# A change to a kernel

A Trainium2 kernel in Tile. Each change is traced through the code before it is run; then its result is given, and at the end why.

## The inputs

From the reference program:

~~~python
kernel_name = 'mk_gnn_preln_d4_gnn_r8_9f9e7b'
~~~

The reference program's inputs, by name, type and shape:

~~~text
x: float32 [512, 512]
src: int32 [16384]
dst: int32 [16384]
L0_gnn_Wq: float32 [512, 512]
L0_gnn_bq: float32 [512]
L0_gnn_Wk: float32 [512, 512]
L0_gnn_bk: float32 [512]
L0_gnn_Wv: float32 [512, 512]
L0_gnn_bv: float32 [512]
L0_gnn_Wo: float32 [512, 512]
L0_gnn_bo: float32 [512]
L0_gnn_W1: float32 [512, 1024]
L0_gnn_b1: float32 [1024]
L0_gnn_W2: float32 [1024, 512]
L0_gnn_b2: float32 [512]
L0_gnn_g1: float32 [512]
L0_gnn_be1: float32 [512]
L0_gnn_g2: float32 [512]
L0_gnn_be2: float32 [512]
L1_gnn_wc: float32 [512, 512]
L1_gnn_wn: float32 [512, 512]
L1_gnn_bias: float32 [512]
L2_gnn_gate_W: float32 [512, 4]
L2_gnn_gate_b: float32 [4]
L2_gnn_Wl: float32 [4, 2, 512, 512]
L2_gnn_bl: float32 [4, 2, 512]
L2_gnn_Wr: float32 [4, 2, 512, 512]
L3_gnn_W: float32 [512, 512]
L3_gnn_b: float32 [512]
~~~

## The kernel

This version passes the check below. Parts that the changes do not touch are left out, as marked.

~~~python
from contextlib import ExitStack
import concourse.bass as bass
import concourse.tile as tile
from concourse import mybir
from concourse.masks import make_identity
from concourse._compat import with_exitstack
F32 = mybir.dt.float32
F16 = mybir.dt.float16
BF16 = mybir.dt.bfloat16
R = mybir.dt.float32r
I32 = mybir.dt.int32
AF = mybir.ActivationFunctionType
ALU = mybir.AluOpType
AX = mybir.AxisListType
PSUM = bass.MemoryType.PSUM
P = 128
N = 512
D = 512
E = 16384
NB = N // P
KB = D // P
H = 8
HD = D // H
FF = 2 * D
FB = FF // P
NX = 4
NCH = E // P
EPS = 1e-5
DIGIT = 3
M = N // 2
FAR = 2.0 ** 13
LEAST = 2.0 ** -64
# ... lines 33 to 37 left out
):
    nc = tc.nc
    const = ctx.enter_context(tc.tile_pool(name="const", bufs=1))
    wpool = ctx.enter_context(tc.tile_pool(name="wpool", bufs=5))
    bcp = ctx.enter_context(tc.tile_pool(name="bcp", bufs=6))
    small = ctx.enter_context(tc.tile_pool(name="small", bufs=4))
    rows = ctx.enter_context(tc.tile_pool(name="rows", bufs=2))
    ps_mm = tc.alloc_tile_pool(name="ps_mm", bufs=2, space=PSUM)
    ps_lo = tc.alloc_tile_pool(name="ps_lo", bufs=2, space=PSUM)
    ps_sc = tc.alloc_tile_pool(name="ps_sc", bufs=1, space=PSUM)
    banks = [(ps_mm, "mm"), (ps_mm, "mm"), (ps_lo, "lo")]
    taken = [0]
    def bank(name):
        pool, tag = banks[taken[0] % len(banks)]
        taken[0] += 1
        return pool.tile([P, 512], F32, tag=tag, name=name)
    nc.scalar.preload_act_table_set("natural_log_exp_and_others")
    sd_i = const.tile([P, 2, NCH], I32, name="sd_i")
    xs = const.tile([P, NB, D], F32, name="xs")
    nc.sync.dma_start(sd_i[:, 0, :], src.rearrange("(p c) -> p c", p=P))
    nc.scalar.dma_start(sd_i[:, 1, :], dst.rearrange("(p c) -> p c", p=P))
    nc.sync.dma_start(xs[:, 0, :], x[0:P, :])
    nc.scalar.dma_start(xs[:, 1, :], x[P:2 * P, :])
    vec_r = const.tile([40, P], F32, name="vec_r")
    BQ, BK, B1, BL, G1, BE1 = 0, 4, 8, 16, 32, 36
    def load_vecs():
        at = 0
        for v in (bq, bk, b1, *(bl[e, 0] for e in range(NX)), g1, be1):
            n = v.shape[0] // P
            nc.sync.dma_start(vec_r[at:at + n, :], v.rearrange("(r c) -> r c", c=P))
            at += n
        assert at == 40
    def load_w(ap, name, q=nc.sync):
        t = wpool.tile([P, KB, 512], F32, tag="w", name=name)
        q.dma_start(t, ap.rearrange("(k p) f -> p k f", p=P))
        return t
    def load_bc(v, name):
        t = bcp.tile([P, 512], F32, tag="bc", name=name)
        nc.sync.dma_start(t, bass.AP(tensor=v.tensor, offset=v.offset, ap=[[0, P], [1, 512]]))
        return t
    wk = load_w(Wk, "wk")
    wq = load_w(Wq, "wq", nc.scalar)
    for b in (2, 3):
        nc.sync.dma_start(xs[:, b, :], x[b * P:(b + 1) * P, :])
    load_vecs()
    wv = load_w(Wv, "wv")
    bv_b = load_bc(bv, "bv_b")
    gw = const.tile([P, KB, NX], F32, name="gw")
    nc.sync.dma_start(gw, gate_W.rearrange("(k p) e -> p k e", p=P))
    gb = const.tile([P, NX], F32, name="gb")
# ... lines 88 to 94 left out
    ones = const.tile([P, 1], F32, name="ones")
    nc.vector.memset(ones, 1.0)
    iota_h = const.tile([P, M], F16, name="iota_h")
    iota8 = const.tile([P, P, 8], F16, name="iota8")
    with tc.tile_pool(name="iotap", bufs=1) as iotap:
        iota8_i = iotap.tile([P, P, 8], I32, name="iota8_i")
        nc.gpsimd.iota(iota8_i, pattern=[[1, P], [0, 8]], base=0, channel_multiplier=0)
        nc.vector.tensor_copy(iota8, iota8_i)
        iota_i = iotap.tile([P, M], I32, name="iota_i")
        nc.gpsimd.iota(iota_i, pattern=[[1, M]], base=0, channel_multiplier=0)
        nc.gpsimd.tensor_copy(iota_h, iota_i)
    ident = const.tile([P, P], F32, name="ident")
    make_identity(nc, ident)
    minus_r = const.tile([P, P], R, name="minus_r")
    nc.vector.tensor_scalar(minus_r, ident, -1.0, None, op0=ALU.mult)
    ones_f = const.tile([P, P], F32, name="ones_f")
    nc.vector.memset(ones_f, 1.0)
    ones_r = const.tile([P, P], R, name="ones_r")
    nc.vector.tensor_copy(ones_r, ones_f)
    tri_i = const.tile([P, NX, NX], I32, name="tri_i")
    nc.gpsimd.iota(tri_i, pattern=[[1, NX], [-1, NX]], base=0, channel_multiplier=0)
    tri = const.tile([P, NX, NX], F32, name="tri")
    nc.vector.tensor_scalar(tri, tri_i, 0.0, None, op0=ALU.is_gt)
    h = const.tile([P, NB, D], F32, name="h")
    hT = const.tile([P, KB, N], F32, name="hT")
    def rsqrt_begin(ve, n, name):
        lv = small.tile([P, n], F32, tag=f"lv{n}", name=f"lv_{name}")
        nc.scalar.activation(lv, ve, AF.Ln)
        r0 = small.tile([P, n], F32, tag=f"r0{n}", name=f"r0_{name}")
        nc.scalar.activation(r0, lv, AF.Exp, scale=-0.5)
        return ve, r0, n, name
    def rsqrt_end(ve, r0, n, name):
        t = small.tile([P, n], F32, tag=f"nt{n}", name=f"nt_{name}")
        nc.vector.tensor_mul(t, r0, r0)
        nc.vector.tensor_mul(t, t, ve)
        nc.vector.tensor_scalar(t, t, -0.5, 1.5, op0=ALU.mult, op1=ALU.add)
        rs = small.tile([P, n], F32, tag=f"rs{n}", name=f"rs_{name}")
        nc.vector.tensor_mul(rs, t, r0)
        return rs
    def stats_begin(some, name):
        n = len(some)
        mv = small.tile([P, n, 2], F32, tag=f"mv{n}", name=f"mv_{name}")
        for i, row in enumerate(some):
            st = small.tile([P, 6], F32, tag="st", name=f"st_{name}_{i}")
            nc.vector.bn_stats(st, row)
            nc.vector.bn_aggr(mv[:, i, :], st)
        ve = small.tile([P, n], F32, tag=f"ve{n}", name=f"ve_{name}")
        nc.vector.tensor_scalar(ve, mv[:, :, 1], EPS, None, op0=ALU.add)
        return mv, rsqrt_begin(ve, n, name)
    def stats_end(begun):
        return begun[0], rsqrt_end(*begun[1])
    def stats(some, name):
        return stats_end(stats_begin(some, name))
    def norm_relu_begin(blocks, name):
        mv, begun = stats_begin([xs[:, b, :] for b in blocks], f"{name}{blocks[0]}")
        ts = []
        for i, b in enumerate(blocks):
            t = rows.tile([P, D], F32, tag="r0", name=f"nr_{name}{b}")
            nc.vector.tensor_scalar(t, xs[:, b, :], mv[:, i, 0:1], 0.0, op0=ALU.subtract, op1=ALU.max)
            ts.append(t)
        return ts, begun
    def norm_relu_end(blocks, name, begun, first=None):
        rs = rsqrt_end(*begun[1])
        for i, b in enumerate(blocks):
            nc.scalar.activation(h[:, b, :], begun[0][i], AF.Copy, scale=rs[:, i:i + 1])
            if first is not None:
                nc.scalar.activation(first, begun[0][i], AF.Copy, scale=rs[:, i:i + 1])
    def norm_relu(blocks, name, first=None):
        norm_relu_end(blocks, name, norm_relu_begin(blocks, name), first)
    def turn(dst_t, src_t, b, name):
        p = bank(f"tp_{name}{b}")
        for k in range(KB):
            nc.tensor.transpose(p[:, k * P:(k + 1) * P], src_t[:, b, k * P:(k + 1) * P], ident)
        nc.scalar.copy(dst_t[:, :, b * P:(b + 1) * P], p.rearrange("p (k n) -> p k n", k=KB))
    def mm(p, pairs):
        for i, (a, c) in enumerate(pairs):
            nc.tensor.matmul(p, a, c, start=(i == 0), stop=(i == len(pairs) - 1))
    def blk(t, k, j):
        return t[:, k, j * P:(j + 1) * P]
    vecs = const.tile([P, 40], F32, name="vecs")
    ffp = tc.alloc_tile_pool(name="ffp", bufs=1)
    att = tc.alloc_tile_pool(name="att", bufs=1)
    qT = att.tile([P, KB, N], F32, name="qT")
    kT = att.tile([P, KB, N], F32, name="kT")
    v = att.tile([P, NB, D], F32, name="v")
    none = att.tile([P, NB, N], F32, name="none")
    deg = const.tile([P, NB + 2], F32, name="deg")
    sq = const.tile([P, 2 * NB], F32, name="sq")
    deg_p = ctx.enter_context(tc.tile_pool(name="deg_p", bufs=1, side="right", reuse_waits="tile"))
    C = deg_p.tile([P, NB, N], R, name="C")
    ideg_b = deg_p.tile([P, N], F32, name="ideg_b")
    cnt = deg_p.tile([P, NB], F32, name="cnt")
    ct_p = tc.alloc_tile_pool(name="ct_p", bufs=1, side="right")
    CT = ct_p.tile([P, NB, N], R, name="CT")
    W = N // 2
    LEFT, RIGHT = slice(0, W), slice(W, N)
    def first_norm(blocks, begun):
        mv, rs = stats_end(begun)
        nb = small.tile([P, 2], F32, tag="nb", name=f"nb{blocks[0]}")
        nc.vector.scalar_tensor_tensor(nb, mv[:, :, 0], -1.0, rs, op0=ALU.mult, op1=ALU.mult)
        for i, b in enumerate(blocks):
            nc.scalar.activation(h[:, b, :], xs[:, b, :], AF.Relu, bias=nb[:, i:i + 1], scale=rs[:, i:i + 1])
    def project_mm(w, off, j, cols):
        p = bank(f"pqk{off}_{j}_{cols.start}")[:, :W]
        mm(p, [(blk(w, k, j), hT[:, k, cols]) for k in range(KB)])
        return p
    def project_out(p, t, off, j, cols):
        nc.scalar.activation(t[:, j, cols], p, AF.Identity, bias=vecs[:, off + j:off + j + 1])
    def project(w, t, off, j, cols):
        project_out(project_mm(w, off, j, cols), t, off, j, cols)
    AHEAD = 12
    cps = ps_lo.tile([P, M], F32, tag="lo", name="cps")
    ohp = tc.alloc_tile_pool(name="ohp", bufs=8)
    ohd = {}
    by_act = {}
    def row_act(c):
        if c < NCH and c % 16 in (5, 10, 15):
            dist = ohp.tile([P, M], F16, tag="dist", bufs=2, name=f"dist{c}")
            nc.scalar.activation(dist, iota_h, AF.Abs, bias=nsrc[:, c:c + 1])
            by_act[c] = ohp.tile([P, M], BF16, tag="oha", bufs=5, name=f"oha{c}")
            nc.scalar.activation(by_act[c], dist, AF.Relu, bias=dw_f[:, c:c + 1], scale=ndw[:, c:c + 1])
    def count(c):
        if c % 8 == 0:
            ohd[0] = ohp.tile([P, P, 8], F16, tag="ohd", bufs=3, name=f"ohd{c}")
            nc.vector.tensor_tensor(ohd[0], iota8, dlow_h[:, None, c:c + 8].to_broadcast([P, P, 8]), op=ALU.is_equal)
        if c in by_act:
            ohs = by_act.pop(c)
        else:
            ohs = ohp.tile([P, M], BF16, tag="ohs", name=f"ohs{c}")
            nc.vector.tensor_scalar(ohs, iota_h, src_f[:, c:c + 1], dw_f[:, c:c + 1],
                                    op0=ALU.is_equal, op1=ALU.mult)
        nc.tensor.matmul(cps, ohd[0][:, :, c % 8], ohs, start=(c == 0), stop=(c == NCH - 1))
    def turn_vecs():
        pv = bank("pv")
        nc.tensor.transpose(pv[:, :40], vec_r, ident[:40, :40])
        nc.scalar.copy(vecs, pv[:, :40])
    def place(i):
        hf, b = divmod(i, NB)
        return hf, b, slice(hf * W, (hf + 1) * W)
    psc, sm, far, rz, aps = {}, {}, {}, {}, {}
    def scores(i):
        hf, b, cols = place(i)
        psc[i] = ps_sc.tile([P, H, W], F32, tag="sc", name=f"psc{i}")
        for j in range(KB):
            for g in range(2):
                o = g * HD
                nc.tensor.matmul(psc[i][:, 4 * g + j, :], kT[o:o + HD, j, b * P:(b + 1) * P], qT[o:o + HD, j, cols],
                                 start=(j % 2 == 0), stop=True, skip_group_check=True)
    def maximum(i):
        hf, b, cols = place(i)
        if i == 0:
            m = rows.tile([P, D], F32, tag="r1", name="m0")[:, :W]
        else:
            m = soft.tile([P, W], F32, tag="m", name=f"m{i}")
        nc.vector.tensor_reduce(m, psc[i].rearrange("p h n -> p n h"), axis=AX.X, op=ALU.max)
        sm[i] = (soft.tile([P, H, W], F32, tag="s", bufs=3, name=f"s{i}"), m)
    def maximum_far(i):
        hf, b, cols = place(i)
        far[i] = soft.tile([P, W], R, tag="mr", name=f"mr{i}")
        nc.vector.tensor_add(far[i], sm[i][1], none[:, b, cols])
    def minus_max(i):
        for g in range(H // 2):
            nc.tensor.matmul(psc[i][:, 2 * g:2 * g + 2, :], minus_r, far[i][:, None, :].to_broadcast([P, 2, W]),
                             start=False, stop=True, skip_group_check=True)
    def exponent(i):
        s, m = sm[i]
        for g in (slice(0, 4), slice(4, 8)):
            nc.scalar.activation(s[:, g, :], psc[i][:, g, :], AF.Exp, scale=1.0 / 8.0)
    def squares(i):
        _, m = sm[i]
        nc.scalar.activation(m, m, AF.Square, accum_out=sq[:, i:i + 1])
    def total(i):
        s, _ = sm[i]
        za = soft.tile([P, 4, W], F32, tag="za", bufs=2, name=f"za{i}")
        nc.vector.tensor_add(za, s[:, 0:4, :], s[:, 4:8, :])
        nc.vector.tensor_add(za[:, 0:2, :], za[:, 0:2, :], za[:, 2:4, :])
        z = za[:, 2, :]
        nc.vector.scalar_tensor_tensor(z, za[:, 0, :], H * LEAST, za[:, 1, :], op0=ALU.max, op1=ALU.add)
        r = soft.tile([P, 1, W], F32, tag="r", name=f"r{i}")
        nc.scalar.activation(r[:, 0, :], z, AF.Ln)
        nc.scalar.activation(r[:, 0, :], r[:, 0, :], AF.Exp, scale=-1.0)
        rz[i] = (z, r)
    def weight(i):
        z, r = rz[i]
        nc.vector.scalar_tensor_tensor(z, z, -1.0, r[:, 0, :], op0=ALU.mult, op1=ALU.mult)
        nc.vector.scalar_tensor_tensor(r[:, 0, :], z, 2.0, r[:, 0, :], op0=ALU.add, op1=ALU.mult)
        rz[i] = r
    def spread(i):
        s, _ = sm[i]
        nc.vector.scalar_tensor_tensor(s, s, LEAST, rz[i].to_broadcast([P, H, W]), op0=ALU.max, op1=ALU.mult)
    def gather(i):
        hf, b, cols = place(i)
        s, _ = sm[i]
        if b == 0:
            aps[hf] = [ps_lo.tile([P, 2, W], F32, tag="lo", name=f"aps{hf}_{k}") for k in range(2)]
        for j in range(KB):
            for g in range(2):
                o = g * HD
                nc.tensor.matmul(aps[hf][j // 2][o:o + HD, j % 2, :], v[:, b, (2 * j + g) * HD:(2 * j + g + 1) * HD],
                                 s[:, 4 * g + j, :], start=(b == 0 and j % 2 == 0), stop=(b == NB - 1),
                                 skip_group_check=True)
    def v_mm(b, p=None, ks=range(KB)):
        p = bank(f"pv{b}") if p is None else p
        for k in ks:
            nc.tensor.matmul(p, blk(hT, k, b), wv[:, k, :], start=(k == 0), stop=(k == KB - 1))
        return p
    def v_add(b, p):
        nc.vector.tensor_add(v[:, b, :], p, bv_b)
    def add_bo(b):
        nc.vector.tensor_add(h[:, b, :], h[:, b, :], bo_b)
    def heads_out(hf):
        for k in range(2):
            nc.scalar.copy(qT[:, 2 * k:2 * k + 2, hf * W:(hf + 1) * W], aps[hf][k])
    def wo_mm(b, p, ks):
        for k in ks:
            nc.tensor.matmul(p, blk(qT, k, b), wo[:, k, :], start=(k == 0), stop=(k == KB - 1))
    def residual(p, b, name):
        y = rows.tile([P, D], F32, tag="r0", name=f"{name}{b}")
        nc.vector.tensor_add(y, p, h[:, b, :])
        return y
    def count_turn(b):
        p = bank(f"pc{b}")
        for j in range(NB):
            nc.tensor.transpose(p[:, j * P:(j + 1) * P], blk(CT, j, b).bitcast(F32), ident)
        return lambda: nc.scalar.activation(C[:, b, :], p, AF.Copy, accum_out=cnt[:, b:b + 1])
    def norm1(b, y, mv, rs, i=0):
        nc.vector.tensor_scalar(h[:, b, :], y, mv[:, i, 0:1], rs[:, i:i + 1], op0=ALU.subtract, op1=ALU.mult)
    def turn1(hf):
        ps = [bank(f"tp_h1_{hf}_{i}").rearrange("p (k n) -> p k n", k=2) for i in range(2)]
        for i in range(2):
            for k in range(KB):
                nc.tensor.transpose(ps[k // 2][:, k % 2, i * P:(i + 1) * P], h[:, 2 * hf + i, k * P:(k + 1) * P], ident)
        for k in range(KB):
            nc.scalar.activation(hT[:, k, hf * W:(hf + 1) * W], ps[k // 2][:, k % 2, :], AF.Identity,
                                 bias=vecs[:, BE1 + k:BE1 + k + 1], scale=vecs[:, G1 + k:G1 + k + 1])
    def affine1(b):
        nc.vector.tensor_mul(h[:, b, :], h[:, b, :], g1_b)
        nc.vector.tensor_add(h[:, b, :], h[:, b, :], be1_b)
    ffT = {}
    def ff_up_mm(hf, f):
        if f == 0:
            ffT[hf] = ffp.tile([P, FB, W], F32, tag="ffT", name=f"ffT{hf}")
        p = bank(f"pff{hf}_{f}").rearrange("p (i n) -> p i n", i=2)
        for i in range(2):
            mm(p[:, i, :], [(blk(w1[f // 4], k, (f + i) % 4), hT[:, k, hf * W:(hf + 1) * W]) for k in range(KB)])
        return p
    def ff_up_out(hf, f, p):
        for i in range(2):
            nc.scalar.activation(ffT[hf][:, f + i, :], p[:, i, :], AF.Relu,
                                 bias=vecs[:, B1 + f + i:B1 + f + i + 1])
    def ff_up(hf, f):
        ff_up_out(hf, f, ff_up_mm(hf, f))
    def ff_down(b, p, fs):
        c = (b % 2) * P
        for f in fs:
            nc.tensor.matmul(p, ffT[b // 2][:, f, c:c + P], w2[f // 4][:, f % 4, :], start=(f == 0), stop=(f == FB - 1))
    def norm2_a(b, y):
        mv, begun = stats_begin([y], f"l2_{b}")
        t = rows.tile([P, D], F32, tag="r1", name=f"t2_{b}")
        nc.vector.scalar_tensor_tensor(t, y, mv[:, 0, 0:1], g2_b, op0=ALU.subtract, op1=ALU.mult)
        return t, begun
    def norm2_b(b, t, begun):
        rs = rsqrt_end(*begun)
        nc.vector.scalar_tensor_tensor(xs[:, b, :], t, rs, xs[:, b, :], op0=ALU.mult, op1=ALU.add)
        return norm_relu_begin((b,), "n1_")
    def norm2_c(b, begun):
        norm_relu_end((b,), "n1_", begun)
    def add_be2(b):
        nc.vector.tensor_add(xs[:, b, :], xs[:, b, :], be2_b)
    top = const.tile([P, 1], F32, name="top")
    def digits(b):
        di = soft.tile([P, 2, M], I32, tag="di", bufs=4, name=f"di{b}")
        for g in range(2):
            at = DIGIT * (2 * b + g)
            if 2 * b + g < 2 * NB - 1:
                nc.vector.tensor_scalar(di[:, g, :], vi, at, (1 << DIGIT) - 1,
                                        op0=ALU.logical_shift_right, op1=ALU.bitwise_and)
            else:
                nc.vector.tensor_scalar(di[:, g, :], vi, at, None, op0=ALU.logical_shift_right)
                nc.vector.tensor_reduce(top, di[:, g, :], axis=AX.X, op=ALU.max)
                nc.vector.tensor_scalar(deg[:, NB:NB + 1], top, float(1 << DIGIT), float(4 * E),
                                        op0=ALU.is_ge, op1=ALU.mult)
        di = di.rearrange("p g n -> p (g n)")
        nc.vector.tensor_scalar(none[:, b, :], di, 0.0, FAR, op0=ALU.is_equal, op1=ALU.mult)
        return lambda: nc.scalar.activation(CT[:, b, :], di, AF.Copy, accum_out=deg[:, b:b + 1])
    def score_check():
        most = const.tile([P, 1], F32, name="most")
        nc.vector.tensor_reduce(most, sq, axis=AX.X, op=ALU.max)
        nc.vector.tensor_scalar(deg[:, NB + 1:NB + 2], most, 2.0 ** 34, float(4 * E), op0=ALU.is_ge, op1=ALU.mult)
    def check_mm():
        pall = bank("pall")
        nc.tensor.matmul(pall[:1, :NB + 2], ones, deg, start=True, stop=True)
        return pall
    def check_out(pall):
        total = const.tile([1, 1], F32, name="total")
        nc.vector.tensor_reduce(total, pall[:1, :NB + 2], axis=AX.X, op=ALU.add)
        nc.vector.tensor_scalar(flag, total, float(E), None, op0=ALU.not_equal)
    ET = mybir.EngineType
    with tc.manual_schedule(engines={ET.PE, ET.DVE, ET.Activation}):
        pk = {}
        first = [(wk, kT, BK, j, LEFT) if i == 0 else (wq, qT, BQ, j, LEFT) for j in range(KB) for i in range(2)]
        first += [(wk, kT, BK, j, RIGHT) for j in range(2)]
        slow_i = const.tile([P, NCH], I32, name="slow_i")
        nc.vector.tensor_scalar(slow_i, sd_i[:, 0, :], M - 1, None, op0=ALU.bitwise_and)
        src_f = const.tile([P, NCH], F32, name="src_f")
        nc.vector.tensor_copy(src_f, slow_i)
        dlow_i = const.tile([P, NCH], I32, name="dlow_i")
        nc.vector.tensor_scalar(dlow_i, sd_i[:, 1, :], P - 1, None, op0=ALU.bitwise_and)
        dlow_h = const.tile([P, NCH], F16, name="dlow_h")
        nc.vector.tensor_copy(dlow_h, dlow_i)
        shi = const.tile([P, NCH], I32, name="shi")
        nc.vector.tensor_scalar(shi, sd_i[:, 0, :], 8, None, op0=ALU.logical_shift_right)
        dw_i = const.tile([P, NCH], I32, name="dw_i")
# ... lines 408 to 412 left out
        nsrc = const.tile([P, NCH], F32, name="nsrc")
        nc.vector.tensor_scalar(nsrc, src_f, -1.0, None, op0=ALU.mult)
        ndw = const.tile([P, NCH], F32, name="ndw")
        nc.vector.tensor_scalar(ndw, dw_f, -1.0, None, op0=ALU.mult)
        for c in range(NCH):
            if c == 3:
                begun = stats_begin([xs[:, b, :] for b in (0, 1)], "n0_0")
                for i in range(c, AHEAD + c):
                    row_act(i)
            if c == 6:
                first_norm((0, 1), begun)
            if c in (11, 13):
                turn(hT, h, (c - 11) // 2, "h0_")
            if c == 16:
                begun = stats_begin([xs[:, b, :] for b in (2, 3)], "n0_2")
            if c == 19:
                turn_vecs()
            if c == 20:
                first_norm((2, 3), begun)
            if c in (27, 30):
                turn(hT, h, 2 + (c - 27) // 3, "h0_")
            i, at = divmod(c - 17, 9)
            if 0 <= i < len(first):
                w, t, off, j, cols = first[i]
                if at == 0:
                    pk[i] = project_mm(w, off, j, cols)
                elif at == 5:
                    project_out(pk[i], t, off, j, cols)
            if c == NCH - 8:
                scores(0)
            if c >= 3:
                row_act(c + AHEAD)
            count(c)
        ohp.release()
        soft = tc.alloc_tile_pool(name="soft", bufs=2, reuse_waits="tile")
        vi = soft.tile([P, M], I32, tag="vi", bufs=1, name="vi")
        banks[:] = [(ps_mm, "mm")]
        maximum(0)
        pk = [project_mm(wk, BK, j, RIGHT) for j in (3, 2)]
# ... lines 452 to 456 left out
        project_out(pk[0], kT, BK, 3, RIGHT)
# ... lines 458 to 460 left out
        project_out(pk[1], kT, BK, 2, RIGHT)
# ... lines 462 to 479 left out
        p = project_mm(wq, BQ, 2, RIGHT)
        project_out(p, qT, BQ, 2, RIGHT)
# ... lines 482 to 484 left out
        p = project_mm(wq, BQ, 3, RIGHT)
# ... lines 486 to 489 left out
        project_out(p, qT, BQ, 3, RIGHT)
        exponent(2)
        weight(1)
        spread(1)
        p = project_mm(wq, BQ, 0, RIGHT)
        project_out(p, qT, BQ, 0, RIGHT)
        scores(3)
        total(2)
        p = project_mm(wq, BQ, 1, RIGHT)
        project_out(p, qT, BQ, 1, RIGHT)
        gather(1)
        maximum(3)
# ... lines 502 to 535 left out
        ys = [residual(pw[0], 0, "y")]
        st = [stats_begin(ys[:1], "l1_0")]
        wo_mm(1, pw[1], range(KB))
        spread(4)
        rs = [stats_end(st[0])]
        ys.append(residual(pw[1], 1, "y"))
        st.append(stats_begin(ys[1:], "l1_1"))
        scores(6)
        gather(4)
# ... lines 545 to 572 left out
        ps_x = tc.alloc_tile_pool(name="ps_x", bufs=4, space=PSUM, reuse_waits="tile")
# ... lines 574 to 604 left out
        y = residual(pw[0], 2, "y")
        st = stats_begin([y], "l1_2")
        n1 = norm2_b(0, *a2)
        norm1(2, y, *stats_end(st))
        y = residual(pw[1], 3, "y")
        st = stats_begin([y], "l1_3")
        norm2_c(0, n1)
        norm1(3, y, *stats_end(st))
# ... lines 613 to 632 left out
        ideg = const.tile([P, NB], F32, name="ideg")
        icnt = const.tile([P, NB], F32, name="icnt")
        nanf = const.tile([P, NB], F32, name="nanf")
        nc.vector.tensor_scalar(ideg, deg[:, :NB], 1.0, None, op0=ALU.max)
        nc.vector.reciprocal(ideg, ideg)
        isd1 = const.tile([P, NB], F32, name="isd1")
        nc.vector.tensor_scalar(isd1, deg[:, :NB], 1.0, None, op0=ALU.add)
        rs4 = rsqrt_end(*rsqrt_begin(isd1, NB, "isd"))
        isd = const.tile([P, NB], F32, name="isd")
# ... lines 642 to 648 left out
        banks[:] = [(ps_mm, "mm")]
        turn(hT, h, 0, "h2_")
        turn(hT, h, 1, "h2_")
        banks[:] = [(ps_x, "x")]
        p2, p3 = bank("pf22"), bank("pf23")
# ... lines 654 to 664 left out
    ps = tc.alloc_tile_pool(name="ps", bufs=8, space=PSUM, reuse_waits="tile")
    banks[:] = [(ps, "ps")]
    ffp.release()
    def split_hi(hi, lo, full):
        nc.scalar.copy(hi, full)
        return lambda: nc.vector.tensor_sub(lo, full, hi.bitcast(F32))
    def split(hi, lo, full):
        split_hi(hi, lo, full)()
    main = ctx.enter_context(tc.tile_pool(name="main", bufs=1, reuse_waits="tile"))
    two = ctx.enter_context(tc.tile_pool(name="two", bufs=2, reuse_waits="tile"))
    ws = ctx.enter_context(tc.tile_pool(name="ws", bufs=4, reuse_waits="tile"))
    uu = ctx.enter_context(tc.tile_pool(name="uu", bufs=6, reuse_waits="tile"))
    def quarter(t, a, b):
        return t[:, 2 * a:2 * a + 2, W * b:W * (b + 1)]
    def left_steps(t, s, keep=None):
        a11, a12, a21, a22 = (quarter(t, j, i) for i in range(2) for j in range(2))
        last = a21 if keep is None else keep
        return (a11, a12, s[:, 2], a22, s[:, 0], s[:, 1], last), [
            lambda: nc.vector.tensor_add(s[:, 0], a21, a22),
            lambda: nc.vector.tensor_sub(s[:, 1], s[:, 0], a11),
            lambda: nc.vector.tensor_sub(last, a11, a21),
            lambda: nc.vector.tensor_sub(s[:, 2], a12, s[:, 1])]
    def right_steps(t, s, keep=None):
        b11, b12, b21, b22 = (quarter(t, i, j) for i in range(2) for j in range(2))
        last = b12 if keep is None else keep
        return (b11, b21, b22, s[:, 2], s[:, 0], s[:, 1], last), [
            lambda: nc.vector.tensor_sub(s[:, 0], b12, b11),
            lambda: nc.vector.tensor_sub(s[:, 1], b22, s[:, 0]),
            lambda: nc.vector.tensor_sub(last, b22, b12),
            lambda: nc.vector.tensor_sub(s[:, 2], b21, s[:, 1])]
    def all_of(factors, steps):
        for step in steps:
            step()
        return factors
    def left_sums(*a):
        return all_of(*left_steps(*a))
    def right_sums(*a):
        return all_of(*right_steps(*a))
    def halves(name):
        return bank(name).rearrange("p (m n) -> p m n", m=2)
    def product(p, i, some, fresh=False):
        for m in range(2):
            for l, r in some:
                for k in range(2):
                    nc.tensor.matmul(p[:, m, :], l[i][:, k, m * P:(m + 1) * P], r[i][:, k, :], start=fresh,
                                     stop=(k == 1), skip_group_check=True)
                    fresh = False
    def plus(x, p, y=None):
        t = uu.tile([P, 2, W], F32, tag="u", name="u_sum") if y is None else y
        nc.vector.tensor_add(t, p, x)
        return t
    def seven(name, terms, first, result):
        pa, pb, pc = (halves(f"{name}_{i}") for i in "abc")
        for t in range(len(terms)):
            for p, i in ((pa, 0), (pb, 5), (pc, 4)):
                product(p, i, terms[t:t + 1], t == 0)
        left, right = first(pa)
        u2 = plus(right, pb, None)
        product(pb, 6, terms)
# ... lines 724 to 731 left out
    def sums_tile(name):
        return ws.tile([P, 3, 2, W], F32, tag="ws", name=f"ws_{name}")
    def weights0(e):
        l = []
        for nm, src_w in (("wr0", Wr), ("wl0", Wl)):
            w = load_w(src_w[e, 0], f"{nm}_{e}")
            l.append(left_sums(w, sums_tile(f"{nm}_{e}")))
        return l
    wcs, wns = load_w(wc, "wcs"), load_w(wn, "wns")
    bias1_b = load_bc(bias1, "bias1_b")
    pair = main.tile([P, 2, NB, D], F32, tag="pair", name="pair")
    beta = pair.bitcast(R)
    hs = main.tile([P, 2, NB, D], R, tag="hs", name="hs")
    def beta_quarter(i, j, value):
        return split_hi(*(beta[:, g, 2 * i:2 * i + 2, j * W:(j + 1) * W] for g in range(2)), value)
    def add_bias1(b):
        nc.vector.tensor_add(xs[:, b, :], xs[:, b, :], bias1_b)
    def alpha_mm(b):
        p = bank(f"pal{b}")
        mm(p, [(blk(hT, k, b), wcs[:, k, :]) for k in range(KB)])
        return lambda: nc.vector.tensor_add(xs[:, b, :], p, xs[:, b, :])
    def gamma_mm(b, p=None, some=range(NB)):
        p = bank(f"psu{b}") if p is None else p
        for j in some:
            for i in range(2):
                nc.tensor.matmul(p, blk(CT, j, b), beta[:, i, j, :], start=(j == 0 and i == 0),
                                 stop=(j == NB - 1 and i == 1))
        return lambda: nc.vector.scalar_tensor_tensor(xs[:, b, :], p, icnt[:, b:b + 1], xs[:, b, :],
                                                      op0=ALU.mult, op1=ALU.add)
    def gamma_begin(b):
        return norm_relu_begin((b,), "n2_")
    def gamma_end(b, begun):
        norm_relu_end((b,), "n2_", begun, hs[:, 0, b, :])
    def hs_low(b):
        nc.vector.tensor_sub(hs[:, 1, b, :], h[:, b, :], hs[:, 0, b, :].bitcast(F32))
    def turn_pe(b):
        p = bank(f"tp_h3_{b}")
        for k in range(KB):
            nc.tensor.transpose(p[:, k * P:(k + 1) * P], h[:, b, k * P:(k + 1) * P], ident)
        return lambda: nc.scalar.copy(hT[:, :, b * P:(b + 1) * P], p.rearrange("p (k n) -> p k n", k=KB))
    def gates_mm(b):
        mm(pg[:, b * NX:(b + 1) * NX], [(blk(hT, k, b), gw[:, k, :]) for k in range(KB)])
    def around_mm(b):
        for k in range(KB):
            for i in range(2):
                nc.tensor.matmul(pag[k], blk(hs[:, i, :, :], b, k), C[:, b, :], start=(b == 0 and i == 0),
                                 stop=(b == NB - 1 and i == 1))
    with tc.manual_schedule(engines={ET.PE, ET.DVE, ET.Activation}):
        RB, rb = right_steps(wns, sums_tile("wns"))
        ub, last = (uu.tile([P, 2, W], F32, tag="u", name=n) for n in ("u_first", "u_last"))
        L, ls = left_steps(hT, sums_tile("hT"), last)
        B = [(L, RB)]
# ... lines 784 to 876 left out
        spair = main.tile([P, 2, NB, D], F32, tag="pair", name="sums")
        sums = spair.rearrange("p g s (k n) -> p g s k n", k=2)
        agT = main.tile([P, KB, N], F32, tag="agT", name="agT")
        XR = [right_sums(hT, sums[:, 0, 0:3], sums[:, 0, 3])]
# ... lines 881 to 885 left out
    te_p = ctx.enter_context(tc.tile_pool(name="te_p", bufs=1, side="right", reuse_waits="tile"))
    def copied(p):
        t = uu.tile([P, 2, W], F32, tag="u", name="u_first")
        nc.scalar.copy(t, p)
        return t, t
    eTs = {}
    def weights1(e):
        wl = load_w(Wl[e, 1], f"wl1_{e}")
        wr = load_w(Wr[e, 1], f"wr1_{e}")
        b = load_bc(bl[e, 1], f"bl_b{e}")
        l = right_sums(wl, sums_tile(f"wl1_{e}"))
        r = right_sums(wr, sums_tile(f"wr1_{e}")) if e < NX - 1 else wr
        return l, r, b
    def hidden(e, ws0):
        eT = two.tile([P, KB, N], F32, tag="eT", name=f"eT{e}")
        def result(i, j, value):
            v = value(None)
            for m in range(2):
                o = BL + e * KB + 2 * i + m
                nc.scalar.activation(eT[:, 2 * i + m, j * W:(j + 1) * W], v[:, m, :], AF.Relu, bias=vecs[:, o:o + 1])
        seven(f"pe{e}", [(ws0[0], XR[0]), (ws0[1], XR[1])], copied, result)
        eTs[e] = eT
    def gates():
        lg = main.tile([P, NB, NX], F32, name="lg")
        nc.vector.tensor_add(lg, pg[:, :NB * NX].rearrange("p (b e) -> p b e", e=NX),
                             gb[:, None, :].to_broadcast([P, NB, NX]))
        rank = main.tile([P, NB, NX], F32, name="rank")
        for b in range(NB):
            lj = lg[:, b, None, :].to_broadcast([P, NX, NX])
            li = lg[:, b, :, None].to_broadcast([P, NX, NX])
            ra = small.tile([P, NX, NX], F32, tag="ra", name=f"ra{b}")
            rb = small.tile([P, NX, NX], F32, tag="rb", name=f"rb{b}")
# ... lines 918 to 922 left out
        gt = main.tile([P, NB, NX], F32, name="gt")
        g4 = main.tile([P, NB], F32, name="g4")
# ... lines 925 to 927 left out
        z4 = main.tile([P, NB], F32, name="z4")
# ... lines 929 to 933 left out
    def close(e, b, t, zz, gt):
        q = bank(f"pq{e}_{b}")
        mm(q, [(blk(C, a, b), zz[:, i, a, :]) for a in range(NB) for i in range(2)])
        nc.vector.scalar_tensor_tensor(t, q, ideg[:, b:b + 1], t, op0=ALU.mult, op1=ALU.add)
        r = rows.tile([P, D], F32, tag="r1", name=f"re{e}_{b}")
        nc.scalar.activation(r, t, AF.Relu, scale=gt[:, b, e:e + 1])
        nc.vector.tensor_add(xs[:, b, :], xs[:, b, :], r)
    scratch = h.rearrange("p s (k n) -> p s k n", k=2)
    def outer(e, w, gt):
        wl, wr, bl_b = w
        eT = eTs[e]
        L = left_sums(eT, scratch[:, 0:3], scratch[:, 3])
        zz = main.tile([P, 2, NB, D], R, tag="hs", name=f"zz{e}")
        def result_z(i, j, value):
            v = value(None)
            hi, lo = (zz[:, g, 2 * i:2 * i + 2, j * W:(j + 1) * W] for g in range(2))
            split(hi, lo, v)
        seven(f"pz{e}", [(L, wl)], copied, result_z)
        te = te_p.tile([P, NB, D], F32, tag="te", name=f"te{e}")
        if e < NX - 1:
            bias = [bl_b[:, None, j * W:(j + 1) * W].to_broadcast([P, 2, W]) for j in range(2)]
            def first_o(p):
                ts = []
                for j in range(2):
                    t = uu.tile([P, 2, W], F32, tag="u", name=f"u_b{e}_{j}")
                    nc.vector.tensor_add(t, p, bias[j])
                    ts.append(t)
                return ts
            def result_o(i, j, value):
                t = te[:, 2 * i:2 * i + 2, j * W:(j + 1) * W]
                if (i, j) == (0, 0):
                    nc.vector.tensor_add(t, value(None), bias[0])
                else:
                    value(t)
# ... lines 968 to 980 left out
    def weighted(b, w3, b3_b, gs):
        p = bank(f"ph{b}")
        mm(p, [(blk(hT, k, b), w3[:, k, :]) for k in range(KB)])
        t = rows.tile([P, D], F32, tag="r0", name=f"th{b}")
        nc.vector.tensor_add(t, p, b3_b)
        gg = rows.tile([P, D], F32, tag="r1", name=f"gg{b}")
        nc.scalar.activation(gs[:, 0, b, :], t, AF.Copy, scale=isd[:, b:b + 1])
        nc.scalar.activation(gg, t, AF.Copy, scale=isd[:, b:b + 1])
        nc.vector.tensor_sub(gs[:, 1, b, :], gg, gs[:, 0, b, :].bitcast(F32))
    def sums_of(p, b, some, gs):
        for c in some:
            for i in range(2):
                nc.tensor.matmul(p, blk(C, c, b), gs[:, i, c, :], start=(c == 0 and i == 0),
                                 stop=(c == NB - 1 and i == 1))
    def out_of(p, b, parts):
        r = rows.tile([P, D], F32, tag="r1", name=f"rm{b}")
        o = uu.tile([P, 2, W], F32, tag="u", name=f"o{b}").rearrange("p m n -> p (m n)")
        n = D // parts
        for i in range(parts):
            c = slice(i * n, (i + 1) * n)
            nc.scalar.activation(r[:, c], p[:, c], AF.Relu, scale=isd[:, b:b + 1])
            nc.vector.tensor_add(o[:, c], r[:, c], xs[:, b, c])
            q = (nc.sync, nc.scalar)[i]
            q.dma_start(out[b * P:(b + 1) * P, c], o[:, c])
    with tc.manual_schedule(engines={ET.PE}):
# ... lines 1006 to 1022 left out
        gs = main.tile([P, 2, NB, D], R, tag="hs", name="gs")
# ... lines 1024 to 1047 left out
):
    nc = tc.nc
    const = ctx.enter_context(tc.tile_pool(name="const", bufs=1))
    wpool = ctx.enter_context(tc.tile_pool(name="wpool", bufs=5))
    bcp = ctx.enter_context(tc.tile_pool(name="bcp", bufs=6))
    ohp = ctx.enter_context(tc.tile_pool(name="ohp", bufs=8))
    small = ctx.enter_context(tc.tile_pool(name="small", bufs=4))
    rows = ctx.enter_context(tc.tile_pool(name="rows", bufs=3))
    ps_acc = ctx.enter_context(tc.tile_pool(name="ps_acc", bufs=4, space=PSUM))
    ps = ctx.enter_context(tc.tile_pool(name="ps", bufs=4, space=PSUM))
    def bank(name):
        return ps.tile([P, 512], F32, tag="ps", name=name)
    sd_i = const.tile([P, 2, NCH], I32, name="sd_i")
    nc.sync.dma_start(sd_i[:, 0, :], src.rearrange("(p c) -> p c", p=P))
    nc.sync.dma_start(sd_i[:, 1, :], dst.rearrange("(p c) -> p c", p=P))
    xs = const.tile([P, NB, D], F32, name="xs")
    for b in range(NB):
        nc.sync.dma_start(xs[:, b, :], x[b * P:(b + 1) * P, :])
    vec_r = const.tile([32, P], F32, name="vec_r")
    at = 0
# ... lines 1068 to 1072 left out
    BQ, BK, B1, BL = 0, 4, 8, 16
    def load_w(ap, name):
        t = wpool.tile([P, KB, 512], F32, tag="w", name=name)
        nc.sync.dma_start(t, ap.rearrange("(k p) f -> p k f", p=P))
        return t
    def load_bc(v, name):
        t = bcp.tile([P, 512], F32, tag="bc", name=name)
        nc.sync.dma_start(t, bass.AP(tensor=v.tensor, offset=v.offset, ap=[[0, P], [1, 512]]))
        return t
    wq = load_w(Wq, "wq")
    wk = load_w(Wk, "wk")
    wv = load_w(Wv, "wv")
    bv_b = load_bc(bv, "bv_b")
    gw = const.tile([P, KB, NX], F32, name="gw")
    nc.sync.dma_start(gw, gate_W.rearrange("(k p) e -> p k e", p=P))
    gb = const.tile([P, NX], F32, name="gb")
# ... lines 1089 to 1091 left out
    ident = const.tile([P, P], F32, name="ident")
    make_identity(nc, ident)
    ones = const.tile([P, 1], F32, name="ones")
    nc.vector.memset(ones, 1.0)
    iota_i = const.tile([P, N], I32, name="iota_i")
    nc.gpsimd.iota(iota_i, pattern=[[1, N]], base=0, channel_multiplier=0)
    iota_h = const.tile([P, N], F16, name="iota_h")
    nc.vector.tensor_copy(iota_h, iota_i)
    tri_i = const.tile([P, NX, NX], I32, name="tri_i")
    nc.gpsimd.iota(tri_i, pattern=[[1, NX], [-1, NX]], base=0, channel_multiplier=0)
    tri = const.tile([P, NX, NX], F32, name="tri")
    nc.vector.tensor_scalar(tri, tri_i, 0.0, None, op0=ALU.is_gt)
    sd_f = const.tile([P, 2, NCH], F32, name="sd_f")
    nc.vector.tensor_copy(sd_f, sd_i)
    h = const.tile([P, NB, D], F32, name="h")
    hT = const.tile([P, KB, N], F32, name="hT")
    def stats(row, name):
        st = small.tile([P, 6], F32, tag="st", name=f"st_{name}")
        nc.vector.bn_stats(st, row)
        mv = small.tile([P, 2], F32, tag="mv", name=f"mv_{name}")
        nc.vector.bn_aggr(mv, st)
        ve = small.tile([P, 1], F32, tag="ve", name=f"ve_{name}")
        nc.vector.tensor_scalar(ve, mv[:, 1:2], EPS, None, op0=ALU.add)
        sq = small.tile([P, 1], F32, tag="sq", name=f"sq_{name}")
        nc.scalar.activation(sq, ve, AF.Sqrt)
        rs = small.tile([P, 1], F32, tag="rs", name=f"rs_{name}")
        nc.vector.reciprocal(rs, sq)
        return mv, rs
    def norm_relu(b, name):
        mv, rs = stats(xs[:, b, :], f"{name}{b}")
        t = rows.tile([P, D], F32, tag="r0", name=f"nr_{name}{b}")
        nc.vector.tensor_scalar(t, xs[:, b, :], mv[:, 0:1], 0.0, op0=ALU.subtract, op1=ALU.max)
        nc.scalar.activation(h[:, b, :], t, AF.Copy, scale=rs)
    def turn(dst_t, src_t, b, name):
        p = bank(f"tp_{name}{b}")
        for k in range(KB):
            nc.tensor.transpose(p[:, k * P:(k + 1) * P], src_t[:, b, k * P:(k + 1) * P], ident)
        nc.scalar.copy(dst_t[:, :, b * P:(b + 1) * P], p.rearrange("p (k n) -> p k n", k=KB))
    def mm(p, pairs):
        for i, (a, c) in enumerate(pairs):
            nc.tensor.matmul(p, a, c, start=(i == 0), stop=(i == len(pairs) - 1))
    def blk(t, k, j):
        return t[:, k, j * P:(j + 1) * P]
    vecs = const.tile([P, 32], F32, name="vecs")
# ... lines 1136 to 1138 left out
    cps = [ps_acc.tile([P, 512], F32, tag="acc", name=f"cps{j}") for j in range(NB)]
    for c in range(NCH):
        ohs = ohp.tile([P, N], F16, tag="ohs", name=f"ohs{c}")
        nc.vector.tensor_scalar(ohs, iota_h, sd_f[:, 0, c:c + 1], None, op0=ALU.is_equal)
        ohd = ohp.tile([P, N], F16, tag="ohd", name=f"ohd{c}")
# ... lines 1144 to 1149 left out
    CT = const.tile([P, NB, N], F32, name="CT")
    mask = const.tile([P, NB, N], F16, name="mask")
    deg = const.tile([P, NB], F32, name="deg")
# ... lines 1153 to 1155 left out
    def layer0():
        with tc.tile_pool(name="att", bufs=1) as att, tc.tile_pool(name="att2", bufs=2) as att2:
            qT = att.tile([P, KB, N], F32, name="qT")
            kT = att.tile([P, KB, N], F32, name="kT")
            v = att.tile([P, NB, D], F32, name="v")
            aoT = att.tile([P, KB, N], F32, name="aoT")
# ... lines 1162 to 1170 left out
            aps = [ps_acc.tile([P, 512], F32, tag="acc", name=f"aps{j}") for j in range(KB)]
            def av(b, s):
                for hh in range(H):
                    o = (hh % 2) * HD
                    nc.tensor.matmul(aps[hh // 2][o:o + HD, :], v[:, b, hh * HD:(hh + 1) * HD], s[:, hh, :],
                                     start=(b == 0), stop=(b == NB - 1), skip_group_check=True)
            before = None
            for b in range(NB):
                s = att2.tile([P, H, N], F32, name=f"s{b}", tag="s")
# ... lines 1180 to 1185 left out
                m = att.tile([P, 4, N], F32, name=f"m{b}", tag="tree")
# ... lines 1187 to 1191 left out
                z = att.tile([P, 4, N], F32, name=f"z{b}", tag="tree")
# ... lines 1193 to 1206 left out
            for b in range(NB):
                p = bank(f"pwo{b}")
                mm(p, [(blk(aoT, k, b), wo[:, k, :]) for k in range(KB)])
                y = rows.tile([P, D], F32, tag="r0", name=f"y{b}")
                nc.vector.tensor_add(y, p, h[:, b, :])
                mv, rs = stats(y, f"l1_{b}")
                t = rows.tile([P, D], F32, tag="r1", name=f"t{b}")
# ... lines 1214 to 1216 left out
    def adjacency(ahT, ah):
        for j in range(NB):
            nc.gpsimd.tensor_scalar(ahT[:, j, :], CT[:, j, :], ideg[:, j:j + 1], None, op0=ALU.mult)
        for b in range(NB):
            p = bank(f"pah{b}")
            for j in range(NB):
                nc.tensor.transpose(p[:, j * P:(j + 1) * P], ahT[:, j, b * P:(b + 1) * P], ident)
            nc.scalar.copy(ah[:, b, :], p)
    layer0()
    main = ctx.enter_context(tc.tile_pool(name="main", bufs=1))
    two = ctx.enter_context(tc.tile_pool(name="two", bufs=2))
    ideg = const.tile([P, NB], F32, name="ideg")
    nc.vector.tensor_scalar(ideg, deg, 1.0, None, op0=ALU.max)
    nc.vector.reciprocal(ideg, ideg)
    isd = const.tile([P, NB], F32, name="isd")
# ... lines 1232 to 1237 left out
    cnt = const.tile([P, NB], F32, name="cnt")
    nc.vector.tensor_copy(cnt, pcnt[:, :NB])
    icnt = const.tile([P, NB], F32, name="icnt")
    nc.vector.tensor_scalar(icnt, cnt, 1.0, None, op0=ALU.max)
    nc.vector.reciprocal(icnt, icnt)
    nanf = const.tile([P, NB], F32, name="nanf")
    nc.vector.reciprocal(nanf, cnt)
    nc.vector.tensor_scalar(nanf, nanf, 0.0, None, op0=ALU.mult)
    ahT = main.tile([P, NB, N], F32, tag="beta", name="ahT")
    ah = main.tile([P, NB, N], F32, name="ah")
# ... lines 1248 to 1253 left out
    ffT = main.tile([P, FB, N], F32, name="ffT")
# ... lines 1255 to 1263 left out
    for b in range(NB):
        p = bank(f"pf2{b}")
        mm(p, [(blk(ffT, f, b), w2[f // 4][:, f % 4, :]) for f in range(FB)])
        y = rows.tile([P, D], F32, tag="r0", name=f"y2{b}")
        nc.vector.tensor_add(y, p, h[:, b, :])
        mv, rs = stats(y, f"l2_{b}")
        t = rows.tile([P, D], F32, tag="r1", name=f"t2{b}")
# ... lines 1271 to 1277 left out
    beta = main.tile([P, NB, D], F32, tag="beta", name="beta")
# ... lines 1279 to 1296 left out
    lg = main.tile([P, NB, NX], F32, name="lg")
    nc.vector.tensor_add(lg, pg[:, :NB * NX].rearrange("p (b e) -> p b e", e=NX),
                         gb[:, None, :].to_broadcast([P, NB, NX]))
    rank = main.tile([P, NB, NX], F32, name="rank")
    for b in range(NB):
        lj = lg[:, b, None, :].to_broadcast([P, NX, NX])
        li = lg[:, b, :, None].to_broadcast([P, NX, NX])
        ra = small.tile([P, NX, NX], F32, tag="ra", name=f"ra{b}")
        rb = small.tile([P, NX, NX], F32, tag="rb", name=f"rb{b}")
# ... lines 1306 to 1310 left out
    gt = main.tile([P, NB, NX], F32, name="gt")
    g4 = main.tile([P, NB], F32, name="g4")
# ... lines 1313 to 1315 left out
    z4 = main.tile([P, NB], F32, name="z4")
# ... lines 1317 to 1320 left out
    agT = main.tile([P, KB, N], F32, tag="agT", name="agT")
# ... lines 1322 to 1326 left out
    for e in range(NX):
# ... lines 1328 to 1335 left out
        eT = two.tile([P, KB, N], F32, tag="eT", name=f"eT{e}")
# ... lines 1337 to 1342 left out
        zz = two.tile([P, NB, D], F32, tag="zz", name=f"zz{e}")
# ... lines 1344 to 1347 left out
        for b in range(NB):
# ... lines 1349 to 1351 left out
            t = rows.tile([P, D], F32, tag="r0", name=f"te{e}_{b}")
            nc.vector.tensor_add(t, p, bl_b)
            r = rows.tile([P, D], F32, tag="r1", name=f"re{e}_{b}")
# ... lines 1355 to 1360 left out
    gg = main.tile([P, NB, D], F32, tag="agT", name="gg")
    for b in range(NB):
        p = bank(f"ph{b}")
        mm(p, [(blk(hT, k, b), w3[:, k, :]) for k in range(KB)])
        t = rows.tile([P, D], F32, tag="r0", name=f"th{b}")
        nc.vector.tensor_add(t, p, b3_b)
        nc.scalar.activation(gg[:, b, :], t, AF.Copy, scale=isd[:, b:b + 1])
    for b in range(NB):
        p = bank(f"pm{b}")
        mm(p, [(blk(ah, a, b), gg[:, a, :]) for a in range(NB)])
        t = rows.tile([P, D], F32, tag="r0", name=f"tm{b}")
        nc.vector.scalar_tensor_tensor(t, p, deg[:, b:b + 1], gg[:, b, :], op0=ALU.mult, op1=ALU.add)
        r = rows.tile([P, D], F32, tag="r1", name=f"rm{b}")
        nc.scalar.activation(r, t, AF.Relu, scale=isd[:, b:b + 1])
        o = rows.tile([P, D], F32, tag="r2", name=f"o{b}")
# ... lines 1376 to 1378 left out
def kernel_body(ctx, tc, *args):
    nc = tc.nc
    keep = ctx.enter_context(tc.tile_pool(name="keep", bufs=1))
    flag = keep.tile([1, 1], I32, name="flag")
    fast(tc, flag, *args)
    with tc.If(nc.values_load(flag[:1, :1], min_val=0, max_val=1) > 0):
        general(tc, *args)
_INS = ['x', 'src', 'dst', 'L0_gnn_Wq', 'L0_gnn_bq', 'L0_gnn_Wk', 'L0_gnn_bk', 'L0_gnn_Wv', 'L0_gnn_bv',
# ... lines 1387 to 1389 left out
_OUTS = [((512, 512), 'float32')]
def kernel(**inputs):
# ... lines 1392 to 1398 left out
    for name in _INS:
        a = _np.ascontiguousarray(inputs[name])
        arrays[f"in_{name}_dram"] = a
        args.append(nc.dram_tensor(f"in_{name}_dram", a.shape, _mybir.dt.from_np(a.dtype), kind="ExternalInput").ap())
    for i, (shape, dtype) in enumerate(_OUTS):
        dt = _mybir.dt.from_np(_np.dtype(dtype))
        args.append(nc.dram_tensor(f"out_{i}_dram", shape, dt, kind="ExternalOutput").ap())
# ... lines 1406 to 1411 left out
~~~

## The check

Each version is built for the chip and then run in the instruction-level simulator with its race detector on. The run must end, and the outputs must be finite and agree with the reference within bounds. A version can fail by a data race, a semaphore race, a deadlock, NaN or inf, wrong values, a read of memory that it has not written, or a refusal by the build. The simulator fills memory that was never written with NaN and refuses most reads of bytes that still belong to an earlier tile. Tile gives a tile its slot at its first write; tiles of one tag take their slots in the order in which the code first writes them, while other ready work may be reordered; a deadlock over slots is found when the kernel is built.

## Change 1, to the kernel above

~~~diff
--- before.py
+++ after.py
@@ -208,15 +208,17 @@
     ohd = {}
     by_act = {}
     def row_act(c):
-        if c < NCH and c % 16 in (5, 10, 15):
+        if 5 < c < NCH and c % 16 in (5, 10, 15):
             dist = ohp.tile([P, M], F16, tag="dist", bufs=2, name=f"dist{c}")
             nc.scalar.activation(dist, iota_h, AF.Abs, bias=nsrc[:, c:c + 1])
             by_act[c] = ohp.tile([P, M], BF16, tag="oha", bufs=5, name=f"oha{c}")
             nc.scalar.activation(by_act[c], dist, AF.Relu, bias=dw_f[:, c:c + 1], scale=ndw[:, c:c + 1])
+    def targets(c):
+        ohd[0] = ohp.tile([P, P, 8], F16, tag="ohd", bufs=3, name=f"ohd{c}")
+        nc.vector.tensor_tensor(ohd[0], iota8, dlow_h[:, None, c:c + 8].to_broadcast([P, P, 8]), op=ALU.is_equal)
     def count(c):
-        if c % 8 == 0:
-            ohd[0] = ohp.tile([P, P, 8], F16, tag="ohd", bufs=3, name=f"ohd{c}")
-            nc.vector.tensor_tensor(ohd[0], iota8, dlow_h[:, None, c:c + 8].to_broadcast([P, P, 8]), op=ALU.is_equal)
+        if c % 8 == 0 and c > 0:
+            targets(c)
         if c in by_act:
             ohs = by_act.pop(c)
         else:
@@ -393,7 +395,7 @@
     with tc.manual_schedule(engines={ET.PE, ET.DVE, ET.Activation}):
         pk = {}
         first = [(wk, kT, BK, j, LEFT) if i == 0 else (wq, qT, BQ, j, LEFT) for j in range(KB) for i in range(2)]
-        first += [(wk, kT, BK, j, RIGHT) for j in range(2)]
+        first += [(wk, kT, BK, j, RIGHT) for j in range(KB)]
         slow_i = const.tile([P, NCH], I32, name="slow_i")
         nc.vector.tensor_scalar(slow_i, sd_i[:, 0, :], M - 1, None, op0=ALU.bitwise_and)
         src_f = const.tile([P, NCH], F32, name="src_f")
@@ -414,51 +416,48 @@
         nc.vector.tensor_scalar(nsrc, src_f, -1.0, None, op0=ALU.mult)
         ndw = const.tile([P, NCH], F32, name="ndw")
         nc.vector.tensor_scalar(ndw, dw_f, -1.0, None, op0=ALU.mult)
+        begun = stats_begin([xs[:, b, :] for b in (0, 1)], "n0_0")
+        targets(0)
+        first_norm((0, 1), begun)
+        for i in range(AHEAD):
+            row_act(i)
         for c in range(NCH):
-            if c == 3:
-                begun = stats_begin([xs[:, b, :] for b in (0, 1)], "n0_0")
-                for i in range(c, AHEAD + c):
-                    row_act(i)
-            if c == 6:
-                first_norm((0, 1), begun)
-            if c in (11, 13):
-                turn(hT, h, (c - 11) // 2, "h0_")
+            if c in (3, 5):
+                turn(hT, h, (c - 3) // 2, "h0_")
             if c == 16:
                 begun = stats_begin([xs[:, b, :] for b in (2, 3)], "n0_2")
-            if c == 19:
+            if c == 16:
                 turn_vecs()
             if c == 20:
                 first_norm((2, 3), begun)
             if c in (27, 30):
                 turn(hT, h, 2 + (c - 27) // 3, "h0_")
-            i, at = divmod(c - 17, 9)
+            i, at = divmod(c - 8, 10)
             if 0 <= i < len(first):
                 w, t, off, j, cols = first[i]
                 if at == 0:
                     pk[i] = project_mm(w, off, j, cols)
-                elif at == 5:
+                elif at == 9:
                     project_out(pk[i], t, off, j, cols)
-            if c == NCH - 8:
+            if c == NCH - 24:
                 scores(0)
-            if c >= 3:
-                row_act(c + AHEAD)
+            row_act(c + AHEAD)
             count(c)
         ohp.release()
         soft = tc.alloc_tile_pool(name="soft", bufs=2, reuse_waits="tile")
         vi = soft.tile([P, M], I32, tag="vi", bufs=1, name="vi")
         banks[:] = [(ps_mm, "mm")]
         maximum(0)
-        pk = [project_mm(wk, BK, j, RIGHT) for j in (3, 2)]
+        p = project_mm(wq, BQ, 2, RIGHT)
         nc.vector.tensor_copy(vi, cps)
         d = [digits(0)]
         maximum_far(0)
         minus_max(0)
         squares(0)
-        project_out(pk[0], kT, BK, 3, RIGHT)
+        project_out(p, qT, BQ, 2, RIGHT)
         d.append(digits(1))
         d[0]()
         exponent(0)
-        project_out(pk[1], kT, BK, 2, RIGHT)
         d += [digits(2), digits(3)]
         pv = [v_mm(0)]
         scores(1)
@@ -477,17 +476,15 @@
         exponent(1)
         spread(0)
         v_add(1, pv[1])
-        p = project_mm(wq, BQ, 2, RIGHT)
-        project_out(p, qT, BQ, 2, RIGHT)
+        p = project_mm(wq, BQ, 3, RIGHT)
+        project_out(p, qT, BQ, 3, RIGHT)
         scores(2)
         gather(0)
         total(1)
-        p = project_mm(wq, BQ, 3, RIGHT)
         maximum(2)
         maximum_far(2)
         minus_max(2)
         squares(2)
-        project_out(p, qT, BQ, 3, RIGHT)
         exponent(2)
         weight(1)
         spread(1)
~~~

### Trace

1. Hunks in order.
- `row_act`: the guard gains `5 < c`. New helper `targets(c)` holds the `ohd` write, and `count` skips it at c = 0. Touches tags `dist` (2), `oha` (5), `ohs` (8), `ohd` (3) in `ohp`.
- `first`: grows from 10 to 12 entries, with kT RIGHT j = 2, 3 added.
- Count loop: `stats_begin`, `targets(0)`, `first_norm((0, 1))` and `row_act(0..11)` move ahead of the loop. Turns of blocks 0, 1 move to c = 3, 5 and `turn_vecs` to c = 16. Projections follow `divmod(c - 8, 10)` with evacuation at `at == 9`. `scores(0)` moves to c = 104. Touches tags `mm`, `lo`, `sc` and tiles `h`, `hT`, `vecs`, `qT`, `kT`.
- After the loop: the two kT RIGHT projections go, and qT j = 2 RIGHT takes their place.
- Later: qT j = 3 RIGHT moves to where j = 2 stood.

2. Is chunk 5 still counted? It is absent from `by_act`, so `count(5)` takes the `else` branch: `is_equal` with `src_f`, times `dw_f`. The scalar path gives relu(dw − dw·|iota − src|), which is dw at a match and 0 at distance ≥ 1 for positive dw. The values are the same. `row_act` covers 0..11 before the loop and 12..139 inside it, each once, with `c < NCH` as the bound. `targets(0)` follows the writes of `dlow_h` and `iota8`, and `ohd[0]` is set before `count(0)`.

3. Slots of `oha`. Tile c is written at trip c − 12 and read at trip c. oha10 is written before the loop, oha15 at trip 3, oha21 at 9, oha26 at 14. With three picks per 16 chunks and a window of 12, at most 3 are live against `bufs=5`. Each `dist` is read by the next scalar instruction, so 2 slots suffice.

4. Timetable of projections. Entry i has `project_mm` at c = 8 + 10i and `project_out` at 17 + 10i. Entry 0 runs 8/17, entry 7 runs 78/87, entry 8 runs 88/97, entry 11 runs 118/127. 127 = NCH − 1, so the last evacuation lies inside the loop.

5. Are the inputs written first? LEFT is hT columns 0..255, written by `turn` b = 0, 1 at c = 3, 5, before the first read at c = 8. `h[:, 0:2]` comes from `first_norm` ahead of the loop. RIGHT columns come from c = 27 (b = 2) and c = 30 (`2 + 3 // 3` = 3), and are first read at c = 88. `vecs` is written at c = 16 and first read as bias at c = 17, one trip later, which Tile orders by the dependency.

6. Bank rotation: `banks` = mm, mm, lo, indexed by `taken % 3`. Tag `lo` has 2 slots, one held by `cps` from c = 0 to the `tensor_copy(vi, cps)`, leaving one free. Tag `mm` has 2.
- n0 turn0 (c3) mm; n1 turn1 (c5) mm; both are evacuated at once.
- n2 pk0 (c8–17) lo.
- n3 pv (c16) mm; n4 pk1 (c18–27) mm.
- n5 turn2 (c27) lo; pk0 was read at c17, so the slot is free.
- n6 pk2 (c28–37) mm; the previous holder in turn is pv, freed at c16.
- n7 turn3 (c30) mm; pk1 was read at c27, and pk2 holds the other slot.
- n8 pk3 (c38) lo; n9 pk4 mm; n10 pk5 mm; n11 pk6 lo; n12 pk7 mm; n13 pk8 mm; n14 pk9 lo; n15 pk10 mm; n16 pk11 (c118–127) mm.
From n8 on, each is read one trip before the next is written. No more than 2 `mm` tiles and 1 spare `lo` tile are ever live.

7. Can a fixed engine order close a cycle? For the slots of steps 3 and 6 the last reader is earlier in program order than the write that reuses it, on PE, DVE and ACT alike. At c = 27 the ACT order is the turn2 copy, then `project_out(pk[1])`; turn2 sits in `lo` and needs nothing from pk1. The waits on these slots point backwards, so they close no cycle.

8. `small` and stats. `stats_begin` for (0, 1) is ended by `first_norm` before the loop, and `begun` is rebound at c = 16 and consumed at c = 20. The n = 2 tags see two tiles against 4 slots. `xs[:, 0:2]` is loaded by DMAs issued at the top.

9. `scores(0)` at c = 104: hf = 0, b = 0. It reads `kT[.., j, 0:128]` and `qT[.., j, LEFT]` for j = 0..3, that is entries 0..7, the last evacuated at c = 87. Later evacuations write kT columns 256..511, which are disjoint. `ps_sc` is 8 × 256 × 4 B = 8 KiB, 4 banks, unchanged; with 2 + 2 others the total stays 8. Do its `start` flags disturb `cps`? The Trainium skill, "PSUM — Partial Sum Buffer", states that a first matmul clears written-bits only in the bank holding its output. `psc` and `cps` are live tiles in different banks, so the count keeps accumulating. `psc[0]` is next read by `maximum(0)` after the loop, and its bits stay untouched until `minus_max(0)`, because the matmuls in between go to `cps`, pk10 and pk11.

10. kT RIGHT. `scores(2)` and `scores(3)` read kT columns 256..511 for all j. Entries 8..11 now write j = 0..3 with `wk`, `BK`, finished at c = 127. The removed post-loop pair wrote j = 3, 2; both are replaced. The removed lines carried only Tile-made waits on their own tiles.

11. Post-loop banks, all `mm`. `p` (q2 RIGHT) is written after `maximum(0)` and read after `squares(0)`; `digits`, `minus_max` and `squares` take no bank in between. The other slot holds pk11 until c = 127. Then `v_mm(0)` allocates with fewer live tiles than the two `pk` before. The lines from `scores(1)` to `exponent(1)` are mostly not printed, and the diff leaves them alone.

12. qT RIGHT. j = 2 is written early, j = 3 just before `scores(2)` with `project_mm` and `project_out` adjacent, and j = 0, 1 unchanged around `scores(3)`. All four precede `scores(4)`, the first reader with hf = 1. The name `p` is rebound only after its evacuation. `heads_out` overwrites qT LEFT only after `gather(3)`, and RIGHT later still, so moving projections earlier cannot collide with it.

13. Weight slots. The last read of `wk` moves to c = 118 and the last read of `wq` (j = 1 RIGHT) stays in place. Tag `w` slots are released no later than before, so later loads gain room. No tile, shape, dtype or engine is new; `targets` is the same vector instruction on SBUF operands.

14. Weighing. No uninitialised read, slot shortage or missing projection was found. The riskiest new access is the bias read of `vecs` at c = 17, closed by `if c == 16: turn_vecs()`. Next is the `mm` slot for turn3 at c = 30, closed by `project_out(pk[1])` at c = 27. The version is expected to pass.

Verdict before the run: it passes the check (chance of passing: 90 in 100).

### Result

The version passed the check.

## Why change 1 passed

A near version read memory that it had not written, or went out of bounds:

~~~text
RuntimeError: Attempt to read data for sbuf tensor vecs_167 (id: 40) accessed memory that's uninitialized
~~~

From that version to this one:

~~~diff
--- before.py
+++ after.py
@@ -427,5 +427,5 @@
             if c == 16:
                 begun = stats_begin([xs[:, b, :] for b in (2, 3)], "n0_2")
-            if c == 19:
+            if c == 16:
                 turn_vecs()
             if c == 20:
@@ -438,5 +438,5 @@
                 if at == 0:
                     pk[i] = project_mm(w, off, j, cols)
-                elif at == 5:
+                elif at == 9:
                     project_out(pk[i], t, off, j, cols)
             if c == NCH - 24:
~~~

The tightest place is the bias read in `project_out`, `bias=vecs[:, off + j:off + j + 1]`. The printed writer of `vecs` is the `nc.scalar.copy(vecs, pv[:, :40])` in `turn_vecs()`. The rule comes from the check and the message: for most reads, a bias operand's included, bytes must be written earlier in program order than their first read. Tile orders a read after an earlier write, but it cannot wait on a write traced later.

With `divmod(c - 8, 10)`, entry 0 starts at c = 8. With `elif at == 9:` it is evacuated at c = 17, and `if c == 16: turn_vecs()` stands one trip ahead.

The near version had `at == 5` and `c == 19`. The first read fell at c = 13, six trips before the write, which matches the message naming `vecs_167` as uninitialized. The message names no instruction, but `project_out(pk[0], ...)` at c = 13 is the only printed read of `vecs` ahead of c = 19; the next one, for entry 1, falls at c = 23.

By count both lines are needed (not run). Changing `at` alone reads at 17 against a write at 19. Moving `turn_vecs` alone reads at 13 against a write at 16. The original kernel held `c == 19` and `at == 5` safely because `divmod(c - 17, 9)` put the first read at c = 22. The simulator pass settles nothing about the chip.

The trace in hindsight. Step 5 decided it: `vecs` is written at c = 16 and first read at c = 17, the place where the near version broke.

Step 9 is false in "the matmuls in between go to `cps`, pk10 and pk11". `project_mm(wq, BQ, 2, RIGHT)` also runs before `minus_max(0)`; it writes an `mm` bank, so the conclusion stands. Step 11 claims a gain at `v_mm(0)` that is not there: the old code had already evacuated both `pk` tiles before that line, so in program order no `mm` tile is live there in either version.

Step 2 assumed a positive `dw_f`, whose writer is left out. Step 12 placed `scores(4)`, `gather(3)` and `heads_out` without their calls being printed. The pass settles, for the build, that the slots of steps 3, 6 and 11 suffice and, for the simulator, the orders assumed in step 12.

To carry over. When a change retimes work keyed on a loop index, compute the trip of the first read of each tile filled inside the loop, bias and scale operands included, and check that its writer comes earlier, in an earlier trip or ahead of the read in the same trip.
